# A change to a kernel

A Trainium2 kernel in raw Bass. Each change is traced through the code before it is run; then its result is given, and at the end why.

## The inputs

The reference program's inputs, by name, type and shape:

~~~text
L0_attn_x: float32 [4, 1024, 512]
L0_attn_qn_g: float32 [512]
L0_attn_qn_b: float32 [512]
L0_attn_kvn_g: float32 [512]
L0_attn_kvn_b: float32 [512]
L0_attn_Wq: float32 [512, 512]
L0_attn_bq: float32 [512]
L0_attn_Wkv: float32 [512, 1024]
L0_attn_bkv: float32 [1024]
L0_attn_Wo: float32 [512, 512]
L0_attn_bo: float32 [512]
L0_attn_ln_g: float32 [32]
L0_attn_ln_b: float32 [32]
L0_ffn_w_gate: float32 [2048, 512]
L0_ffn_w_up: float32 [2048, 512]
L0_ffn_w_down: float32 [512, 2048]
L0_c: float32 [4, 512]
L0_wmod: float32 [512, 3072]
~~~

## The kernel

This version passes the check below. Parts that the changes do not touch are left out, as marked.

~~~python
from contextlib import ExitStack
import numpy as np
import concourse.bass as bass
from concourse import mybir
F32 = mybir.dt.float32
F32R = mybir.dt.float32r
ALU = mybir.AluOpType
ACT = mybir.ActivationFunctionType
AX = mybir.AxisListType
P = 128
B = 4
C = 1024
DM = 512
H = 16
HD = DM // H
HID = 2048
KC = DM // P
TB = C // P
NT = B * TB
EPS = 1e-5
MASKED = -1e30
GROUPS = H // 4
# ... lines 23 to 36 left out
    last = max(lag for _, lag in stages)
# ... lines 38 to 53 left out
def stagger_from(eng, periods, length, stages):
    last = max(lag for _, lag in stages)
    assert last <= length
    for u in range(length):
        for stage, lag in stages:
            if u >= lag:
                stage(0, u - lag)
    with eng.Fori(1, periods) as b:
        for u in range(length):
            for stage, lag in stages:
                stage(b, u - lag)
    for u in range(last):
# ... lines 66 to 74 stand in the diff
    with ExitStack() as ctx:
        def sb(name, shape, dt=F32):
            return ctx.enter_context(nc.sbuf_tensor(name, shape, dt))
        def sem(name):
            return ctx.enter_context(nc.semaphore(name))
# ... lines 80 to 88 stand in the diff
        brow = sb("brow", [1, 3 * DM])
        brow_in = sb("brow_in", [1, 3 * DM])
# ... lines 91 to 104 stand in the diff
            for n, v in enumerate((args["qn_g_cols"], args["kvn_g_cols"])):
                sp.dma_start(gains[:, n, :], v).then_inc(row_in, 16)
            for n, v in enumerate((args["qn_b_cols"], args["kvn_b_cols"])):
                sp.dma_start(shifts[:, n, :], v).then_inc(row_in, 16)
# ... lines 109 to 118 stand in the diff
            sp.wait_ge(bias_out, 32)
            sp.dma_start(bias2[:].bitcast(F32), scratch["bias"].ap()).then_inc(bias_back, 16)
            sp.wait_ge(bias_back, 16)
        @block.scalar
        def _(act):
            act.dma_start(w[:, :, 0:DM], args["wq"].rearrange("(k p) n -> p k n", p=P)).then_inc(w_in, 16)
            act.dma_start(w[:, :, DM:], args["wkv"].rearrange("(k p) n -> p k n", p=P)).then_inc(w_in, 16)
            act.wait_ge(c_in, 16)
            act.activation(c_silu[:], c_sb[:], ACT.Silu).then_inc(silu_done, 1)
            for k in range(KC):
                act.wait_ge(folded, 2 * k + 2)
                act.activation(wqkv_hi[:, k, :], w[:, k, :], ACT.Copy).then_inc(hi_done, 1)
        @block.tensor
        def _(pe):
            pe.wait_ge(w_in, 32)
            pe.wait_ge(row_in, 16 * 7)
            for m in range(3):
                for k in range(KC):
                    last = pe.matmul(ps_bias[:, m, :], shifts[:, min(m, 1), k:k + 1], w[:, k, m * DM:(m + 1) * DM],
# ... lines 138 to 150 stand in the diff
            dve.wait_ge(bias_mm, 1)
            dve.tensor_tensor(brow[:], ps_bias[:].rearrange("p m n -> p (m n)"), brow_in[:], ALU.add).then_inc(bias_step, 1)
            for k in range(KC):
                for n, (lo, hi) in enumerate(((0, DM), (DM, 3 * DM))):
                    dve.tensor_scalar(w[:, k, lo:hi], w[:, k, lo:hi], gains[:, n, k:k + 1], None, ALU.mult).then_inc(folded, 1)
            dve.wait_ge(bias_step, 1)
            dve.tensor_copy(bhi[:, 0:3 * DM], brow[:])
            dve.tensor_copy(bhi[:, 3 * DM:], bo_in[:]).then_inc(bias_step, 1)
# ... lines 159 to 180 stand in the diff
            return ctx.enter_context(nc.sbuf_tensor(name, shape, dt))
        def sem(name):
            return ctx.enter_context(nc.semaphore(name))
        ident = sb("a_ident", [P, P])
        ones2 = sb("ones2", [2, P], F32R)
        ones2_f = sb("ones2_f", [2, P])
        cos_t = sb("cos_t", [P, TB, HD])
        sin_t = sb("sin_t", [P, TB, HD])
        mod1 = sb("mod1", [P, B, 2, DM])
# ... lines 190 to 194 left out
        mv = sb("a_mv", [P, 4, 2, 2])
        sd = sb("a_sd", [P, 4, 2])
        rs = sb("a_rs", [P, 4, 2])
        ms2 = sb("a_ms2", [P, 8])
        ms2h = sb("a_ms2h", [P, 8])
# ... lines 200 to 206 left out
        vsum = sb("a_vsum", [P, 4, 2 * H])
        den = sb("a_den", [P, 4, 2 * H])
        rec = sb("a_rec", [P, 4, 2 * H])
        fac = sb("a_fac", [P, 4, 2 * H])
        eps = sb("a_eps", [P, 1])
        spots = sb("a_spots", [1, 8])
# ... lines 213 to 220 stand in the diff
        stored = [sem(f"a_stored{j}") for j in range(4)]
        block = ctx.enter_context(nc.Block())
# ... lines 223 to 237 stand in the diff
                row = scratch["qkv"][bass.ds(b * TB + t, 1)].rearrange("a p n -> p (a n)")
                sp.dma_start(row[:, 0:2 * DM], t2[:, t % 4]).then_inc(stored[t % 4], 16)
                sp.dma_start(row[:, 2 * DM:], v[:, t % 4]).then_inc(stored[t % 4], 16)
            stagger(sp, B, TB, [(load, 0), (store, 8)])
            for j in range(4):
                sp.wait_ge(stored[j], 32 * NT // 4)
# ... lines 244 to 251 stand in the diff
                pool.tensor_tensor(h[:, t % 4], h[:, t % 4], m[:, bass.ds(b * (2 * DM), DM)], ALU.add).then_inc(s["h_ready"], 1)
            def rotate(b, t):
                pool.wait_ge(s["turns_ready"], done(b, t))
                pool.tensor_tensor(t1[:, t % 4], t1[:, t % 4], t2[:, t % 4], ALU.add).then_inc(s["rotated"], 1)
            def centre(b, t):
                pool.wait_ge(s["means"], done(b, t))
                pool.tensor_tensor(t2[:, t % 4].rearrange("p (h d) -> p h d", d=HD), t1[:, t % 4].rearrange("p (h d) -> p h d", d=HD),
                                   hmean[:, t % 4].unsqueeze(2).broadcast_to([P, 2 * H, HD]), ALU.add).then_inc(s["centred"], 1)
            def norm_heads(b, t):
# ... lines 261 to 273 stand in the diff
                dve.wait_ge(x_in[t % 4], b * (16 * TB // 4) + 16 * (t // 4 + 1))
                dve.bn_stats(stats[:, t % 4, 0], x[:, t % 4]).then_inc(s["st1"], 1)
                pause(nc, dve, spots[:, 2:3], None, s["st1"], done(b, t))
                dve.bn_aggr(mv[:, t % 4, 0], stats[:, t % 4, 0]).then_inc(s["mv1"], 1)
# ... lines 278 to 283 stand in the diff
                m = mod1[:].rearrange("p b a n -> p (b a n)")
                dve.scalar_tensor_tensor(out=h[:, t % 4], in0=x[:, t % 4], scalar=mv[:, t % 4, 0, 0:1], in1=m[:, bass.ds(b * (2 * DM) + DM, DM)],
                                         op0=ALU.subtract, op1=ALU.mult).then_inc(s["xh"], 1)
            def stat_h(b, t):
# ... lines 288 to 291 left out
            def norm_h(b, t):
# ... lines 293 to 295 left out
                dve.wait_ge(s["rs2"], done(b, t))
                dve.tensor_scalar(hn[:, t % 4], h[:, t % 4], mv[:, t % 4, 1, 0:1], rs[:, t % 4, 1:2],
                                  ALU.subtract, ALU.mult).then_inc(s["hn_ready"], 1)
            def low(b, t):
# ... lines 300 to 305 stand in the diff
                qk2 = psQ[:, t % 2, 0:2 * DM].rearrange("p (h i e) -> p h i e", i=HD // 2, e=2)
                o2 = t2[:, t % 4].rearrange("p (h i e) -> p h i e", i=HD // 2, e=2)
                sn = sin_t[:, t].rearrange("p (i e) -> p i e", e=2)
                dve.tensor_tensor(t1[:, t % 4].rearrange("p (h d) -> p h d", d=HD), qk,
                                  cos_t[:, t].unsqueeze(1).broadcast_to([P, 2 * H, HD]), ALU.mult)
                for e in range(2):
                    last = dve.tensor_tensor(o2[:, :, :, e], qk2[:, :, :, 1 - e],
                                             sn[:, :, e].unsqueeze(1).broadcast_to([P, 2 * H, HD // 2]), ALU.mult)
                last.then_inc(s["turns_ready"], 1)
            def means(b, t):
                dve.wait_ge(s["rotated"], done(b, t))
                r = t1[:, t % 4].rearrange("p (h d) -> p h d", d=HD)
                dve.tensor_reduce(hsum[:, t % 4], r, AX.X, ALU.add).then_inc(s["sums"], 1)
                dve.wait_ge(s["sums"], done(b, t))
                dve.tensor_scalar(hmean[:, t % 4], hsum[:, t % 4], -1.0 / HD, None, ALU.mult).then_inc(s["means"], 1)
# ... lines 321 to 330 stand in the diff
        def _(act):
            act.wait_ge(s["consts"], 2)
            def root_x(b, t):
                act.wait_ge(s["mv1"], done(b, t))
# ... lines 335 to 350 left out
            def take_v(b, t):
                act.wait_ge(s["qkv_mm"], done(b, t))
                at_least(act, stored[t % 4], b * (32 * TB // 4) + 32 * (t // 4))
                act.activation(v[:, t % 4], psQ[:, t % 2, 2 * DM:], ACT.Copy).then_inc(s["v_ready"], 1)
            def square_heads(b, t):
# ... lines 356 to 367 stand in the diff
                at_least(pe, s["lo_ready"], done(b, t - 2))
                for k in range(KC):
                    last = pe.transpose(psT[:, t % 2, k * P:(k + 1) * P], hn[:, t % 4, k * P:(k + 1) * P], ident[:])
                last.then_inc(s["turned"], 1)
            def product(b, t):
# ... lines 373 to 375 left out
                for m in range(3):
                    out = psQ[:, t % 2, m * DM:(m + 1) * DM]
                    cols = slice(m * DM, (m + 1) * DM)
                    pe.matmul(out, ones2[:], bias2[:, cols], start=True, stop=False)
                    for k in range(KC):
                        hi = hT_hi[:, t % 2, k * P:(k + 1) * P]
                        pe.matmul(out, hi, wqkv_hi[:, k, cols], start=False, stop=False)
                        pe.matmul(out, hi, wqkv_lo[:, k, cols], start=False, stop=False)
                        last = pe.matmul(out, hT_lo[:, t % 2, k * P:(k + 1) * P], wqkv_hi[:, k, cols],
# ... lines 385 to 387 left out
def attention_stage(nc, args, scratch):
    NG = B * GROUPS
    HALF = TB // 2
    W = HALF * P
    ROWS = 3 * HD
    NR = ROWS + 2
    PEAKS = [(j, t, n) for j in range(4) for t in range(TB) for n in range(t // HALF + 1)]
    BLOCKS = [(half, kb) for half in range(2) for kb in range((half + 1) * HALF)]
    U = len(PEAKS)
    assert U == 4 * len(BLOCKS)
    NW = len(BLOCKS)
    LEN = GROUPS * U
    PREP_LAG = 34
    PREP_STEPS = (0, 3, 6, 9)
    STACK_STEPS = (10, 13, 16, 19)
    MAX_LAG = PREP_LAG + 18
# ... lines 404 to 406 left out
    SUM_LAG = WEIGH_LAG + 2
    TAKE_LAG = SUM_LAG
    STORE_LAG = TAKE_LAG + 20
    with ExitStack() as ctx:
        def sb(name, shape, dt=F32):
            return ctx.enter_context(nc.sbuf_tensor(name, shape, dt))
        def sem(name):
            return ctx.enter_context(nc.semaphore(name))
        ident = sb("b_ident", [P, P])
# ... lines 416 to 422 left out
        whole = sb("b_whole", [P, W])
        ln = sb("b_ln", [P, 2])
        ln_q = sb("b_ln_q", [P, 2])
        stack = sb("b_stack", [P, GROUPS, 2, 4, C], F32R)
        top = sb("b_top", [P, 2, 2, 4 * TB])
        least = sb("b_least", [P, 4 * TB])
# ... lines 429 to 431 left out
        sums = sb("b_sums", [P, 2, C])
        few = sb("b_few", [P, 2, C // HD])
        att = sb("b_att", [P, 2, C])
        psA = ctx.enter_context(nc.psum_tensor("b_psA", [P, 3, W], F32))
        psB = ctx.enter_context(nc.psum_tensor("b_psB", [P, 2, W], F32))
# ... lines 437 to 443 stand in the diff
        stack_in = [sem(f"b_stack_in{j}") for j in range(4)]
        stored = sem("b_stored")
        still = sb("b_still", [1, 1])
        spots = sb("b_spots", [1, 2, 4])
        block = ctx.enter_context(nc.Block())
        def place(u):
# ... lines 450 to 461 stand in the diff
            def load(b, u):
                g, hg, w = place(u)
                if w == 0:
                    at_least(sp, s["turned"], count(b, g, 4))
# ... lines 466 to 488 left out
            def store(b, u):
                g, hg, w = place(u)
                if w == U - 1:
                    sp.wait_ge(s["scaled"], count(b, g, 1, 1))
                    sp.dma_start(scratch["att"][hg * P:(hg + 1) * P, bass.ds((b + g // GROUPS) * C, C)], att[:, hg % 2]).then_inc(stored, 16)
            stagger_from(sp, B, LEN, [(load, 0), (lay_peaks, TURN_LAG + 1), (load_v, EXP_LAG - 8), (lay_stacks, PREP_LAG), (store, STORE_LAG)])
# ... lines 495 to 501 stand in the diff
                pool.wait_ge(s["k_ones"], 1 + hg)
# ... lines 503 to 516 stand in the diff
                    for j in range(4):
# ... lines 518 to 530 stand in the diff
                if w in PREP_STEPS:
                    n = PREP_STEPS.index(w)
                    if n == 0:
                        pe.wait_ge(s["qk_in"], count(b, g, 32, 32))
                    at_least(pe, s["whole"], count(b, g, 4, n))
                    at_least(pe, s["peaks_copied"], count(b, g, 1, -1))
                    for t in range(HALF):
                        last = pe.transpose(psM[:, t * P:(t + 1) * P], land[:, 1 - n // 2, (n % 2) * HALF + t], ident[:])
                    last.then_inc(s["turned"], 1)
            def score(b, u):
# ... lines 541 to 545 left out
                lo, hi = n * W, min((n + 1) * W, (t + 1) * P)
                last = hi == (t + 1) * P
                mm = pe.matmul(psA[:, w % 3, 0:hi - lo], stack[0:ROWS, hg, 1, j, t * P:(t + 1) * P],
                               stack[0:ROWS, hg, 0, j, lo:hi], start=True, stop=True)
                if last:
                    mm = pe.matmul(psA[:, w % 3, hi - lo - P:hi - lo], ident_r[:], mask_r[:], start=False, stop=True,
                                   skip_group_check=True)
                mm.then_inc(s["scored"], 1)
# ... lines 554 to 560 stand in the diff
                g, hg, w = place(u)
                half, kb = BLOCKS[w // 4]
                j = w % 4
                if w == 0:
# ... lines 565 to 568 left out
                cols = slice(0, (half + 1) * W - first * P)
# ... lines 570 to 574 left out
            def weigh(b, u, summing):
# ... lines 576 to 578 left out
                half, kb = BLOCKS[w // 4]
# ... lines 580 to 587 left out
                for j in range(4):
                    rows = slice(j * HD, (j + 1) * HD)
                    mm = pe.matmul(out[rows, (first - half * HALF) * P:W], ones[:] if summing else v[:, hg % 2, kb, rows],
                                   probT[:, (w // 4) % 3, j, 0:(half + 1) * W - first * P],
                                   start=(kb == 0), stop=(kb == (half + 1) * HALF - 1), skip_group_check=True)
                mm.then_inc(s["summed" if summing else "weighed"], 1)
            stagger_from(pe, B, LEN, [(turn_peaks, TURN_LAG), (prepare, PREP_LAG), (score, MAX_LAG), (shift, EXP_LAG),
# ... lines 595 to 607 stand in the diff
                g, hg, w = place(u)
                if w in PREP_STEPS:
                    n = PREP_STEPS.index(w)
                    dve.wait_ge(s["hi_done"], count(b, g, 4, n + 1))
                    hi, lo = [halves[:, m, (n % 2) * W:(n % 2 + 1) * W] for m in ((3, 1) if n // 2 else (0, 2))]
                    dve.tensor_tensor(lo, whole[:], hi.bitcast(F32), ALU.subtract).then_inc(s["lo_done"], 1)
            def peak(b, u):
# ... lines 615 to 618 left out
                dve.tensor_reduce(top[:, hg % 2, n, j * TB + t:j * TB + t + 1], psA[:, w % 3, 0:width], AX.X, ALU.max,
                                  negate=True).then_inc(s["maxed"], 1)
            def gather(b, u):
                g, hg, w = place(u)
# ... lines 623 to 640 stand in the diff
                g, hg, w = place(u)
                if w in PREP_STEPS:
                    n = PREP_STEPS.index(w)
                    c = ln if n < 2 else ln_q
# ... lines 645 to 654 left out
            def exponent(b, u):
                g, hg, w = place(u)
                half, kb = BLOCKS[w // 4]
# ... lines 658 to 680 left out
def project_stage(nc, args, scratch, w_hi, w_lo):
    PIECE = HID // 4
    with ExitStack() as ctx:
        def sb(name, shape, dt=F32):
            return ctx.enter_context(nc.sbuf_tensor(name, shape, dt))
        def sem(name):
            return ctx.enter_context(nc.semaphore(name))
        ident = sb("p_ident", [P, P])
# ... lines 689 to 695 left out
        at = sb("p_at", [P, 4, KC, P])
        at_hi = sb("p_at_hi", [P, 2, KC, P], F32R)
        at_lo = sb("p_at_lo", [P, 2, KC, P], F32R)
        x = sb("p_x", [P, 4, DM])
        gated = sb("p_gated", [P, 2, DM])
        x1 = sb("p_x1", [P, 4, DM])
        xh = sb("p_xh", [P, 2, DM])
        stats = sb("p_stats", [P, 4, 6])
        mv = sb("p_mv", [P, 4, 2])
        sd = sb("p_sd", [P, 4])
        rs = sb("p_rs", [P, 4])
        h2 = sb("p_h2", [P, 4, KC, P])
        spots = sb("p_spots", [1, 4])
# ... lines 709 to 715 stand in the diff
        x_in = [sem(f"p_x_in{j}") for j in range(4)]
        x1_out = [sem(f"p_x1_out{j}") for j in range(4)]
        h2_out = [sem(f"p_h2_out{j}") for j in range(4)]
        piece_in = [sem(f"p_piece_in{j}") for j in range(2)]
        block = ctx.enter_context(nc.Block())
        def done(b, t):
            return b * TB + (t + 1)
# ... lines 723 to 725 left out
        def _(sp):
            sp.dma_start(x1[:], args["wo"].rearrange("(k p) n -> p k n", p=P)).then_inc(s["wo_in"], 16)
            sp.dma_start(bias2[:].bitcast(F32), scratch["bias"][:, 3 * DM:]).then_inc(s["wo_in"], 16)
            def load(b, t):
                at_least(sp, s["at_lo"], done(b, t - 4))
                at_least(sp, s["x1"], done(b, t - 4))
                src = scratch["att"].ap().rearrange("(k p) n -> p k n", p=P)
                sp.dma_start(at[:, t % 4], src[:, :, bass.ds(b * C + t * P, P)]).then_inc(at_in[t % 4], 16)
                sp.dma_start(x[:, t % 4], args["x"][bass.ds(b * TB + t, 1)].rearrange("a p n -> p (a n)")).then_inc(x_in[t % 4], 16)
            def store(b, t):
                sp.wait_ge(s["x1"], done(b, t))
                sp.dma_start(scratch["x1"][bass.ds(b * TB + t, 1)].rearrange("a p n -> p (a n)"), x1[:, t % 4]).then_inc(x1_out[t % 4], 16)
            def store_h2(b, t):
                sp.wait_ge(s["h2_ready"], done(b, t))
                dst = scratch["h2"].ap().rearrange("(k p) n -> p k n", p=P)
                sp.dma_start(dst[:, :, bass.ds(b * C + t * P, P)], h2[:, t % 4]).then_inc(h2_out[t % 4], 16)
            stagger(sp, B, TB, [(load, 0), (store, 3), (store_h2, 5)])
            for j in range(4):
                sp.wait_ge(x1_out[j], 16 * NT // 4)
# ... lines 745 to 751 stand in the diff
                for n in range(2):
                    with nc.allow_non_contiguous_dma(reason="a few columns"):
                        pool.dma_start(mod2[:, n, b], scratch["mod"][b, 3 + n, :].rearrange("(k p) -> p k", p=P)).then_inc(s["mod_in"], 16)
            PIECES = [(k, m, h) for k in range(KC) for m in range(2) for h in range(4)]
            def load_piece(n):
                k, m, h = PIECES[n]
                at_least(pool, s["piece_lo"], n - 1)
                src = args["wu_t" if m else "wg_t"][k * P:(k + 1) * P, h * PIECE:(h + 1) * PIECE]
                pool.dma_start(wland[:, n % 2], src).then_inc(piece_in[n % 2], 16)
            load_piece(0)
            for n, (k, m, h) in enumerate(PIECES):
                if n + 1 < len(PIECES):
                    load_piece(n + 1)
                cols = slice(h * PIECE, (h + 1) * PIECE)
# ... lines 766 to 770 left out
        def _(act):
            act.wait_ge(s["wo_in"], 32)
            act.activation(wo_hi[:], x1[:], ACT.Copy).then_inc(s["wo_step"], 1)
            act.wait_ge(s["consts"], 1)
            def high(b, t):
                act.wait_ge(at_in[t % 4], uses(b, t))
                at_least(act, s["projected"], done(b, t - 2))
                act.activation(at_hi[:, t % 2], at[:, t % 4], ACT.Copy).then_inc(s["at_hi"], 1)
            def root(b, t):
                act.wait_ge(s["mv"], done(b, t))
                act.activation(sd[:, t % 4:t % 4 + 1], mv[:, t % 4, 1:2], ACT.Sqrt, bias=eps[:, 0:1]).then_inc(s["sd"], 1)
            def modulate(b, t):
                at_least(act, h2_out[t % 4], uses(b, t - 4))
                pause(nc, act, spots[:, t % 2:t % 2 + 1], psT[0:1, t % 2, 0:1], s["turned"], done(b, t))
                for k in range(KC):
                    m = [mod2[:, n].rearrange("p b k -> p (b k)")[:, bass.ds(b * KC + k, 1)] for n in range(2)]
                    last = act.activation(h2[:, t % 4, k], psT[:, t % 2, k * P:(k + 1) * P], ACT.Identity, bias=m[0], scale=m[1])
                last.then_inc(s["h2_ready"], 1)
            act.wait_ge(s["mod_in"], 16 * 2 * B)
            stagger(act, B, TB, [(root, 3), (high, 0), (modulate, 4)])
        @block.vector
        def _(dve):
# ... lines 793 to 795 left out
            dve.tensor_copy(ones2[:], xh[0:2, 0, 0:P]).then_inc(s["consts"], 1)
            dve.wait_ge(s["consts"], 2)
            dve.wait_ge(s["wo_step"], 1)
            dve.tensor_tensor(wo_lo[:], x1[:], wo_hi[:].bitcast(F32), ALU.subtract).then_inc(s["wo_step"], 1)
# ... lines 800 to 802 left out
                dve.tensor_tensor(at_lo[:, t % 2], at[:, t % 4], at_hi[:, t % 2].bitcast(F32), ALU.subtract).then_inc(s["at_lo"], 1)
# ... lines 804 to 806 left out
                dve.tensor_tensor(gated[:, t % 2], psP[:, t % 2], g, ALU.mult).then_inc(s["gated"], 1)
# ... lines 808 to 810 left out
                dve.tensor_tensor(x1[:, t % 4], gated[:, t % 2], x[:, t % 4], ALU.add).then_inc(s["x1"], 1)
# ... lines 812 to 815 left out
            def norm(b, t):
# ... lines 817 to 819 left out
                dve.wait_ge(s["rs"], done(b, t))
                dve.tensor_scalar(xh[:, t % 2], x1[:, t % 4], mv[:, t % 4, 0:1], rs[:, t % 4:t % 4 + 1],
                                  ALU.subtract, ALU.mult).then_inc(s["xh"], 1)
            dve.wait_ge(s["gate_in"], 16 * B)
# ... lines 824 to 830 stand in the diff
                pe.wait_ge(s["at_lo"], done(b, t))
                at_least(pe, s["gated"], done(b, t - 2))
                out = psP[:, t % 2]
                pe.matmul(out, ones2[:], bias2[:], start=True, stop=False)
                for k in range(KC):
                    pe.matmul(out, at_hi[:, t % 2, k], wo_hi[:, k], start=False, stop=False)
                    pe.matmul(out, at_hi[:, t % 2, k], wo_lo[:, k], start=False, stop=False)
                    last = pe.matmul(out, at_lo[:, t % 2, k], wo_hi[:, k], start=False, stop=(k == KC - 1))
                last.then_inc(s["projected"], 1)
            def turn(b, t):
                pe.wait_ge(s["xh"], done(b, t))
                at_least(pe, s["h2_ready"], done(b, t - 2))
                for k in range(KC):
                    last = pe.transpose(psT[:, t % 2, k * P:(k + 1) * P], xh[:, t % 2, k * P:(k + 1) * P], ident[:])
                last.then_inc(s["turned"], 1)
            stagger(pe, B, TB, [(project, 1), (turn, 3)])
def ffn_stage(nc, args, scratch, w_hi, w_lo, out):
# ... lines 848 to 850 left out
    with ExitStack() as ctx:
        def sb(name, shape, dt=F32):
            return ctx.enter_context(nc.sbuf_tensor(name, shape, dt))
        def sem(name):
            return ctx.enter_context(nc.semaphore(name))
# ... lines 856 to 866 left out
        scaled = sb("f_scaled", [P, 2, DM])
        x1 = sb("f_x1", [P, 4, DM])
# ... lines 869 to 872 left out
        psD = ctx.enter_context(nc.psum_tensor("f_psD", [P, 4, DM], F32))
# ... lines 874 to 879 left out
        block = ctx.enter_context(nc.Block())
        def done(i, c):
            return i * HC + (c + 1)
# ... lines 883 to 908 left out
        def _(pool):
            pool.memset(still[:], 0.0).then_inc(s["still"], 1)
            pool.wait_ge(s["still"], 1)
            def split_wd(i, c):
                at_least(pool, s["down"], done(i, c - 2))
                pause(nc, pool, spots[:, 0:1], still[:], wd_in[c % 2], i * (16 * HC // 2) + 16 * (c // 2 + 1))
                pool.tensor_scalar(wd_hi[:, c % 2], wd[:, c % 2], 1.0, 1.0, ALU.mult, ALU.mult).then_inc(s["wd_hi"], 1)
                pool.wait_ge(s["wd_hi"], done(i, c))
                pool.tensor_tensor(wd_lo[:, c % 2], wd[:, c % 2], wd_hi[:, c % 2].bitcast(F32), ALU.subtract).then_inc(s["wd_lo"], 1)
            stagger(pool, NB, HC, [(split_wd, 0)])
        @block.scalar
        def _(act):
            def split_h(i, c):
                if c == 0:
                    act.wait_ge(s["h_in"], 16 * i + 16)
                    at_least(act, s["up_mm"], HC * i)
                    for k in range(KC):
                        act.activation(hT_hi[:, k], land[:, k], ACT.Copy).then_inc(s["h_hi"], 1)
            def high(i, c):
                act.wait_ge(s["gu"], done(i, c))
                at_least(act, s["down"], done(i, c - 2))
                act.activation(gu_hi[:, c % 2], gu[:, c % 2], ACT.Copy).then_inc(s["gu_hi"], 1)
            def gated(i, c):
                act.wait_ge(s["gate_mm"], done(i, c))
                at_least(act, s["gu"], done(i, c - 2))
                act.activation(silu[:, c % 2], psG[:, c % 2], ACT.Silu).then_inc(s["silu"], 1)
            stagger(act, NB, HC, [(split_h, 0), (high, 1), (gated, 0)])
# ... lines 936 to 958 left out
                        dve.tensor_tensor(scaled[:, t % 2], psD[:, t], gate[:], ALU.mult).then_inc(s["scaled"], 1)
# ... lines 960 to 998 left out
def layer(nc, args, out):
    scratch = {
        "mod": nc.dram_tensor("mod_d", [B, 6, DM], F32),
        "bias": nc.dram_tensor("bias_d", [2, 4 * DM], F32),
        "qkv": nc.dram_tensor("qkv_d", [NT, P, 3 * DM], F32),
        "sums": nc.dram_tensor("sums_d", [2, 4, C], F32),
        "att": nc.dram_tensor("att_d", [DM, B * C], F32),
        "x1": nc.dram_tensor("x1_d", [NT, P, DM], F32),
        "h2": nc.dram_tensor("h2_d", [DM, B * C], F32),
    }
    with ExitStack() as ctx:
        with ExitStack() as inner:
            bias2 = inner.enter_context(nc.sbuf_tensor("bias2", [2, 4 * DM], F32R))
            wqkv_hi = inner.enter_context(nc.sbuf_tensor("wqkv_hi", [P, KC, 3 * DM], F32R))
            wqkv_lo = inner.enter_context(nc.sbuf_tensor("wqkv_lo", [P, KC, 3 * DM], F32R))
# ... lines 1014 to 1016 left out
        w_hi = ctx.enter_context(nc.sbuf_tensor("w_hi", [P, 2, KC, HID], F32R))
# ... lines 1018 to 1023 left out
    cos, sin = np.cos(ang), np.sin(ang)
# ... lines 1025 to 1032 left out
    cos, sin = rotary_tables()
# ... lines 1034 to 1042 left out
    arrays, args = {}, {}
    for name, value in data.items():
        arrays["in_" + name] = np.ascontiguousarray(value)
        args[name] = nc.dram_tensor("in_" + name, value.shape, F32, kind="ExternalInput").ap()
# ... lines 1047 to 1050 left out
~~~

## The check

Each version is built for the chip and then run in the instruction-level simulator with its race detector on. The run must end, and the outputs must be finite and agree with the reference within bounds. A version can fail by a data race, a semaphore race, a deadlock, NaN or inf, wrong values, a read of memory that it has not written, or a refusal by the build. The simulator fills memory that was never written with NaN and refuses most reads of bytes that still belong to an earlier tile. The race detector takes semaphore waits and drains, with what follows from them, as order. Queue order serves between TensorE's matmuls and transposes, except in the row-tile case below; on another engine it does not order a compute instruction's write after an earlier compute instruction's read, whatever the distance. It also counts as data races, when nothing orders them, two engines on one PSUM bank and 32-partition quadrant, reads included; two matmuls from different row tiles of one tiling mode into one bank and quadrant; and two Pool instructions in which different Q7 cores both read or both write the same 16 partitions, the cores being counted from each operand's start partition. A wait on an engine's compute instruction covers its earlier compute instructions. Most reads of SBUF or PSUM bytes last written under another tensor's name are refused, padding included.

## Change 1, to the kernel above

~~~diff
--- before.py
+++ after.py
@@ -66,9 +66,9 @@
         for stage, lag in stages:
             if u < lag:
                 stage(periods, u - lag)
-def make_identity(nc, pool, ident, zeroed, ready):
-    pool.memset(ident[:], 0.0).then_inc(zeroed, 1)
-    pool.wait_ge(zeroed, 1)
+def make_identity(nc, pool, ident, ready):
+    pool.memset(ident[:], 0.0).then_inc(ready, 1)
+    pool.wait_ge(ready, 1)
     pool.affine_select(out=ident[:], in_=ident[:], compare_op=ALU.not_equal, fill=1.0, base=0,
                        pattern=[[-1, P]], channel_multiplier=1).then_inc(ready, 1)
 def setup_stage(nc, args, scratch, wqkv_hi, wqkv_lo, bias2):
@@ -80,9 +80,9 @@
         c_sb = sb("c_sb", [P, KC, B])
         c_silu = sb("c_silu", [P, KC, B])
         wmod = sb("wmod", [P, KC, 6 * DM])
-        rows = sb("mod_rows", [B, 6, DM])
-        sign = sb("sign", [B, 2, DM])
-        size = sb("size", [B, 2, DM])
+        rows = sb("mod_rows", [P, 2, DM])
+        sign = sb("sign", [P, DM])
+        size = sb("size", [P, DM])
         w = sb("w_in", [P, KC, 3 * DM])
         gains = sb("gains", [P, 2, KC])
         shifts = sb("shifts", [P, 2, KC])
@@ -91,14 +91,17 @@
         bo_in = sb("bo_in", [1, DM])
         bhi = sb("bhi", [1, 4 * DM], F32R)
         blo = sb("blo", [1, 4 * DM], F32R)
-        ps_mod = ctx.enter_context(nc.psum_tensor("ps_mod", [B, 4, DM], F32))
+        ps_mod = ctx.enter_context(nc.psum_tensor("ps_mod", [P, 2, DM], F32))
         ps_bias = ctx.enter_context(nc.psum_tensor("ps_bias", [1, 3, DM], F32))
-        c_in, wmod_in, w_in, row_in = sem("c_in"), sem("wmod_in"), sem("w_in_s"), sem("row_in")
+        c_in, w_in, row_in = sem("c_in"), sem("w_in_s"), sem("row_in")
+        wmod_in = [sem(f"wmod_in{n}") for n in range(2)]
         silu_done, mod_mm, bias_mm = sem("silu_done"), sem("mod_mm"), sem("bias_mm")
         rows_copied, rows_step = sem("rows_copied"), sem("rows_step")
-        folded, hi_done, lo_done = sem("folded"), sem("whi_done"), sem("wlo_done")
+        folded, hi_done = sem("folded"), sem("whi_done")
         bias_step, rows_out, bias_out, bias_back = sem("bias_step"), sem("rows_out"), sem("bias_out"), sem("bias_back")
         block = ctx.enter_context(nc.Block())
+        def place(m):
+            return slice(m % 4 * HD, m % 4 * HD + B), m // 4
         @block.sync
         def _(sp):
             sp.dma_start(c_sb[:], args["c_cols"]).then_inc(c_in, 16)
@@ -109,10 +112,15 @@
             sp.dma_start(brow_in[:, 0:DM], args["bq"].rearrange("(a n) -> a n", a=1)).then_inc(row_in, 16)
             sp.dma_start(brow_in[:, DM:], args["bkv"].rearrange("(a n) -> a n", a=1)).then_inc(row_in, 16)
             sp.dma_start(bo_in[:], args["bo"].rearrange("(a n) -> a n", a=1)).then_inc(row_in, 16)
-            sp.dma_start(wmod[:], args["wmod"].rearrange("(k p) n -> p k n", p=P)).then_inc(wmod_in, 16)
-            sp.wait_ge(rows_step, 4)
-            sp.dma_start(scratch["mod"].ap(), rows[:]).then_inc(rows_out, 16)
-            sp.wait_ge(rows_out, 16)
+            for n, cols in enumerate((slice(0, 4 * DM), slice(4 * DM, 6 * DM))):
+                sp.dma_start(wmod[:, :, cols], args["wmod"].rearrange("(k p) n -> p k n", p=P)[:, :, cols]).then_inc(wmod_in[n], 16)
+            sp.wait_ge(rows_copied, 6)
+            for m in (0, 1, 3, 4, 2, 5):
+                if m == 2:
+                    sp.wait_ge(rows_step, 8)
+                at, n = place(m)
+                sp.dma_start(scratch["mod"][:, m, :], rows[at, n]).then_inc(rows_out, 16)
+            sp.wait_ge(rows_out, 16 * 6)
             sp.wait_ge(bias_step, 3)
             sp.dma_start(scratch["bias"][0:1, :], bhi[:].bitcast(F32)).then_inc(bias_out, 16)
             sp.dma_start(scratch["bias"][1:2, :], blo[:].bitcast(F32)).then_inc(bias_out, 16)
@@ -138,13 +146,13 @@
                                      start=(k == 0), stop=(k == KC - 1))
             last.then_inc(bias_mm, 1)
             pe.wait_ge(silu_done, 1)
-            pe.wait_ge(wmod_in, 16)
-            for m in range(6):
-                if m >= 4:
-                    pe.wait_ge(rows_copied, m - 3)
-                for k in range(KC):
-                    last = pe.matmul(ps_mod[:, m % 4, :], c_silu[:, k, :], wmod[:, k, m * DM:(m + 1) * DM],
-                                     start=(k == 0), stop=(k == KC - 1))
+            for n, ms in enumerate((range(4), range(4, 6))):
+                pe.wait_ge(wmod_in[n], 16)
+                for kc in range(KC):
+                    for m in ms:
+                        at, _ = place(m)
+                        last = pe.matmul(ps_mod[at, n], c_silu[:, kc, :], wmod[:, kc, m * DM:(m + 1) * DM],
+                                         start=(kc == 0), stop=(kc == KC - 1), skip_group_check=True)
                 last.then_inc(mod_mm, 1)
         @block.vector
         def _(dve):
@@ -159,22 +167,29 @@
             dve.wait_ge(bias_step, 2)
             dve.tensor_tensor(blo[:, 0:3 * DM], brow[:], bhi[:, 0:3 * DM].bitcast(F32), ALU.subtract)
             dve.tensor_tensor(blo[:, 3 * DM:], bo_in[:], bhi[:, 3 * DM:].bitcast(F32), ALU.subtract).then_inc(bias_step, 1)
-            for k in range(KC):
+            for m in range(6):
+                dve.wait_ge(mod_mm, m // 4 + 1)
+                at, n = place(m)
+                dve.tensor_scalar(rows[at, n], ps_mod[at, n], 1.0 if m % 3 == 1 else 0.0, None, ALU.add).then_inc(rows_copied, 1)
+            dve.wait_ge(rows_copied, 6)
+            for g, m in enumerate((2, 5)):
+                at, n = place(m)
+                dve.tensor_scalar(sign[at], rows[at, n], 0.0, 2.0, ALU.is_ge, ALU.mult)
+                dve.tensor_scalar(size[at], rows[at, n], -1.0, None, ALU.mult).then_inc(rows_step, 1)
+                dve.wait_ge(rows_step, 4 * g + 1)
+                dve.tensor_tensor(size[at], size[at], rows[at, n], ALU.max).then_inc(rows_step, 1)
+                dve.wait_ge(rows_step, 4 * g + 2)
+                dve.tensor_scalar(size[at], size[at], 0.25, None, ALU.max).then_inc(rows_step, 1)
+                dve.wait_ge(rows_step, 4 * g + 3)
+                dve.scalar_tensor_tensor(out=rows[at, n], in0=sign[at], scalar=-1.0, in1=size[at], op0=ALU.add, op1=ALU.mult).then_inc(rows_step, 1)
+            for k in range(KC // 2):
                 dve.wait_ge(hi_done, k + 1)
-                dve.tensor_tensor(wqkv_lo[:, k, :], w[:, k, :], wqkv_hi[:, k, :].bitcast(F32), ALU.subtract).then_inc(lo_done, 1)
-            for m in range(6):
-                dve.wait_ge(mod_mm, m + 1)
-                dve.tensor_scalar(rows[:, m, :], ps_mod[:, m % 4, :], 1.0 if m % 3 == 1 else 0.0, None, ALU.add).then_inc(rows_copied, 1)
-            gates = rows[:].rearrange("b (a m) n -> b a m n", m=3)[:, :, 2, :]
-            dve.wait_ge(rows_copied, 6)
-            dve.tensor_scalar(sign[:], gates, 0.0, 2.0, ALU.is_ge, ALU.mult)
-            dve.tensor_scalar(size[:], gates, -1.0, None, ALU.mult).then_inc(rows_step, 1)
-            dve.wait_ge(rows_step, 1)
-            dve.tensor_tensor(size[:], size[:], gates, ALU.max).then_inc(rows_step, 1)
-            dve.wait_ge(rows_step, 2)
-            dve.tensor_scalar(size[:], size[:], 0.25, None, ALU.max).then_inc(rows_step, 1)
-            dve.wait_ge(rows_step, 3)
-            dve.scalar_tensor_tensor(out=gates, in0=sign[:], scalar=-1.0, in1=size[:], op0=ALU.add, op1=ALU.mult).then_inc(rows_step, 1)
+                dve.tensor_tensor(wqkv_lo[:, k, :], w[:, k, :], wqkv_hi[:, k, :].bitcast(F32), ALU.subtract)
+        @block.gpsimd
+        def _(pool):
+            for k in range(KC // 2, KC):
+                pool.wait_ge(hi_done, k + 1)
+                pool.tensor_tensor(wqkv_lo[:, k, :], w[:, k, :], wqkv_hi[:, k, :].bitcast(F32), ALU.subtract)
 def qkv_stage(nc, args, scratch, wqkv_hi, wqkv_lo, bias2):
     with ExitStack() as ctx:
         def sb(name, shape, dt=F32):
@@ -213,8 +228,8 @@
         still = sb("a_still", [1, 1])
         psT = ctx.enter_context(nc.psum_tensor("a_psT", [P, 2, DM], F32))
         psQ = ctx.enter_context(nc.psum_tensor("a_psQ", [P, 2, 3 * DM], F32))
-        names = ("const_in zeroed ident_ready consts x_read st1 mv1 sd1 rs1 xh scaled h_ready ssq st2 mv2 sd2 rs2 hn_ready "
-                 "turned hi_ready lo_ready qkv_mm v_ready turns_ready rotated sums means centred squared var_sum den_ready "
+        names = ("mod_in0 mod_in turn_in ident_ready consts st1 mv1 sd1 rs1 xh scaled h_ready ssq st2 mv2 sd2 rs2 hn_ready "
+                 "turned hi_ready lo_ready qkv_mm v_ready turns_ready rotated sums means centred squared "
                  "rec_ready fac_ready qk_ready").split()
         s = {n: sem("a_" + n) for n in names}
         x_in = [sem(f"a_x_in{j}") for j in range(4)]
@@ -223,15 +238,23 @@
         TBn = TB
         def done(b, t):
             return b * TBn + (t + 1)
+        def thrice(b, t, n):
+            return b * (3 * TBn) + (3 * t + n)
         @block.sync
         def _(sp):
-            sp.dma_start(cos_t[:], args["cos"].rearrange("(t p) d -> p t d", p=P)).then_inc(s["const_in"], 16)
-            sp.dma_start(sin_t[:], args["sin"].rearrange("(t p) d -> p t d", p=P)).then_inc(s["const_in"], 16)
-            for b in range(B):
-                sp.dma_start(mod1[:, b], scratch["mod"][b, 0:2, :].unsqueeze(0).broadcast_to([P, 2, DM])).then_inc(s["const_in"], 16)
+            def load_mod(b):
+                src = scratch["mod"][b, 0:2, :].unsqueeze(0).broadcast_to([P, 2, DM])
+                sp.dma_start(mod1[:, b], src).then_inc(s["mod_in" if b else "mod_in0"], 16)
+            load_mod(0)
             def load(b, t):
                 at_least(sp, s["xh"], done(b, t - 4))
                 sp.dma_start(x[:, t % 4], args["x"][bass.ds(b * TB + t, 1)].rearrange("a p n -> p (a n)")).then_inc(x_in[t % 4], 16)
+                if isinstance(b, int) and b == 0 and t == 1:
+                    sp.dma_start(cos_t[:], args["cos"].rearrange("(t p) d -> p t d", p=P)).then_inc(s["turn_in"], 16)
+                    sp.dma_start(sin_t[:], args["sin"].rearrange("(t p) d -> p t d", p=P)).then_inc(s["turn_in"], 16)
+                if isinstance(b, int) and b == 0 and t == 3:
+                    for later in range(1, B):
+                        load_mod(later)
             def store(b, t):
                 sp.wait_ge(s["qk_ready"], done(b, t))
                 sp.wait_ge(s["v_ready"], done(b, t))
@@ -244,8 +267,8 @@
         @block.gpsimd
         def _(pool):
             pool.memset(still[:], 0.0)
-            make_identity(nc, pool, ident, s["zeroed"], s["ident_ready"])
-            pool.wait_ge(s["ident_ready"], 1)
+            make_identity(nc, pool, ident, s["ident_ready"])
+            pool.wait_ge(s["ident_ready"], 2)
             def shift_x(b, t):
                 pause(nc, pool, spots[:, 4 + t % 4:5 + t % 4], still[:], s["scaled"], done(b, t))
                 m = mod1[:].rearrange("p b a n -> p (b a n)")
@@ -261,13 +284,11 @@
                 pool.wait_ge(s["fac_ready"], done(b, t))
                 r = t2[:, t % 4].rearrange("p (h d) -> p h d", d=HD)
                 pool.tensor_tensor(r, r, fac[:, t % 4].unsqueeze(2).broadcast_to([P, 2 * H, HD]), ALU.mult).then_inc(s["qk_ready"], 1)
-            pool.wait_ge(s["const_in"], 16 * 6)
             stagger(pool, B, TB, [(shift_x, 1), (norm_heads, 8), (rotate, 5), (centre, 6)])
         @block.vector
         def _(dve):
             dve.memset(ones2_f[:], 1.0).then_inc(s["consts"], 1)
             dve.memset(eps[:], EPS).then_inc(s["consts"], 1)
-            dve.wait_ge(s["const_in"], 16 * 6)
             dve.wait_ge(s["consts"], 2)
             dve.tensor_copy(ones2[:], ones2_f[:]).then_inc(s["consts"], 1)
             def stat_x(b, t):
@@ -278,6 +299,10 @@
             def norm_x(b, t):
                 dve.wait_ge(s["sd1"], done(b, t))
                 dve.reciprocal(rs[:, t % 4, 0:1], sd[:, t % 4, 0:1]).then_inc(s["rs1"], 1)
+                if isinstance(b, int) and t == 0:
+                    dve.wait_ge(s["mod_in0"], 16)
+                elif t == 0:
+                    dve.wait_ge(s["mod_in"], 16 * (B - 1))
                 at_least(dve, s["hn_ready"], done(b, t - 4))
                 at_least(dve, s["ssq"], done(b, t - 4))
                 dve.wait_ge(s["rs1"], done(b, t))
@@ -300,6 +325,8 @@
                 dve.wait_ge(s["hi_ready"], done(b, t))
                 dve.tensor_tensor(hT_lo[:, t % 2], psT[:, t % 2], hT_hi[:, t % 2].bitcast(F32), ALU.subtract).then_inc(s["lo_ready"], 1)
             def turn(b, t):
+                if isinstance(b, int) and b == 0 and t == 0:
+                    dve.wait_ge(s["turn_in"], 32)
                 dve.wait_ge(s["qkv_mm"], done(b, t))
                 at_least(dve, stored[t % 4], b * (32 * TB // 4) + 32 * (t // 4))
                 qk = psQ[:, t % 2, 0:2 * DM].rearrange("p (h d) -> p h d", d=HD)
@@ -321,10 +348,10 @@
             def spread(b, t):
                 dve.wait_ge(s["squared"], done(b, t))
                 dve.tensor_reduce(vsum[:, t % 4], t1[:, t % 4].rearrange("p (h d) -> p h d", d=HD), AX.X, ALU.add)
-                dve.tensor_scalar(ms2h[:, t:t + 1], ms2[:, t:t + 1], 1.0 / HD, None, ALU.mult).then_inc(s["var_sum"], 1)
-                dve.wait_ge(s["var_sum"], done(b, t))
-                dve.tensor_scalar(den[:, t % 4], vsum[:, t % 4], ms2h[:, t:t + 1], EPS, ALU.mult, ALU.add).then_inc(s["den_ready"], 1)
-                dve.wait_ge(s["den_ready"], done(b, t))
+                dve.tensor_scalar(ms2h[:, t:t + 1], ms2[:, t:t + 1], 1.0 / HD, None, ALU.mult).then_inc(s["rec_ready"], 1)
+                dve.wait_ge(s["rec_ready"], thrice(b, t, 1))
+                dve.tensor_scalar(den[:, t % 4], vsum[:, t % 4], ms2h[:, t:t + 1], EPS, ALU.mult, ALU.add).then_inc(s["rec_ready"], 1)
+                dve.wait_ge(s["rec_ready"], thrice(b, t, 2))
                 dve.reciprocal(rec[:, t % 4], den[:, t % 4]).then_inc(s["rec_ready"], 1)
             stagger(dve, B, TB, [(norm_h, 3), (norm_x, 1), (stat_h, 2), (stat_x, 0), (turn, 5), (low, 3), (means, 6), (spread, 7)])
         @block.scalar
@@ -356,12 +383,12 @@
                 act.wait_ge(s["centred"], done(b, t))
                 act.activation(t1[:, t % 4], t2[:, t % 4], ACT.Square).then_inc(s["squared"], 1)
             def factor(b, t):
-                act.wait_ge(s["rec_ready"], done(b, t))
+                act.wait_ge(s["rec_ready"], thrice(b, t, 3))
                 act.activation(fac[:, t % 4], rec[:, t % 4], ACT.Sqrt, scale=ms2[:, t:t + 1]).then_inc(s["fac_ready"], 1)
             stagger(act, B, TB, [(scale_x, 1), (high, 3), (root_h, 2), (root_x, 0), (take_v, 5), (square_h, 2), (square_heads, 6), (factor, 7)])
         @block.tensor
         def _(pe):
-            pe.wait_ge(s["ident_ready"], 1)
+            pe.wait_ge(s["ident_ready"], 2)
             pe.wait_ge(s["consts"], 3)
             def turn_h(b, t):
                 pe.wait_ge(s["hn_ready"], done(b, t))
@@ -437,7 +464,7 @@
         psM = ctx.enter_context(nc.psum_tensor("b_psM", [P, W], F32))
         psO = ctx.enter_context(nc.psum_tensor("b_psO", [P, W], F32))
         psL = ctx.enter_context(nc.psum_tensor("b_psL", [P, W], F32))
-        names = ("mask_in ln_in ln_ready whole zeroed ident_ready consts k_ones qk_in v_in turned hi_done lo_done scored maxed least peak_hi peaks_ready "
+        names = ("mask_in ln_ready whole ident_ready consts k_ones qk_in v_in turned hi_done lo_done scored maxed peaks_ready "
                  "peaks_turned peaks_copied peaks_in shifted expd weighed summed taken sums_out few_in inverted few_out "
                  "wide_in scaled").split()
         s = {n: sem("b_" + n) for n in names}
@@ -450,12 +477,14 @@
             return u // U, u // U % GROUPS, u % U
         def count(b, g, n, more=0):
             return b * (GROUPS * n) + (g * n + more)
+        def very_last(b, u):
+            return isinstance(b, int) and b * GROUPS + u // U == NG - 1
         @block.sync
         def _(sp):
             sp.dma_start(mask[:], args["mask"]).then_inc(s["mask_in"], 16)
             for j in range(4):
                 for n, name in enumerate(("ln_g", "ln_b")):
-                    sp.dma_start(ln[j * HD:(j + 1) * HD, n:n + 1], args[name].rearrange("(d a) -> d a", a=1)).then_inc(s["ln_in"], 16)
+                    sp.dma_start(ln[j * HD:(j + 1) * HD, n:n + 1], args[name].rearrange("(d a) -> d a", a=1)).then_inc(s["mask_in"], 16)
             def rows_of(b, g):
                 src = scratch["qkv"].ap().rearrange("(b t) p n -> b p t n", t=TB)
                 return src[bass.ds(b + g // GROUPS, 1)].rearrange("a p t n -> p (a t) n")
@@ -495,7 +524,7 @@
             sp.wait_ge(stored, 16 * NG)
         @block.gpsimd
         def _(pool):
-            make_identity(nc, pool, ident, s["zeroed"], s["ident_ready"])
+            make_identity(nc, pool, ident, s["ident_ready"])
             pool.memset(still[:], 0.0)
             pool.memset(ones[:], 1.0).then_inc(s["k_ones"], 1)
             for hg in range(GROUPS):
@@ -503,14 +532,14 @@
                 pool.memset(stack[ROWS:NR, hg, 0].bitcast(F32), 1.0).then_inc(s["k_ones"], 1)
             def invert(b, u):
                 g, hg, w = place(u)
-                if w == U - 1:
+                if w == U - 1 and not very_last(b, u):
                     pause(nc, pool, spots[:, hg % 2, 0:1], still[:], s["taken"], count(b, g, 2, 2))
                     pool.dma_start(scratch["sums"][0], sums[0:P:HD, hg % 2]).then_inc(s["sums_out"], 16)
                     pause(nc, pool, spots[:, hg % 2, 1:2], still[:], s["sums_out"], count(b, g, 16, 16))
                     pool.dma_start(few[:, 0], scratch["sums"][0].rearrange("j (a c) -> (j a) c", c=C // HD)).then_inc(s["few_in"], 16)
             def widen(b, u):
                 g, hg, w = place(u)
-                if w == U - 1:
+                if w == U - 1 and not very_last(b, u):
                     pause(nc, pool, spots[:, hg % 2, 2:3], still[:], s["inverted"], count(b, g, 1, 1))
                     pool.dma_start(scratch["sums"][1].rearrange("j (a c) -> (j a) c", c=C // HD), few[:, 1]).then_inc(s["few_out"], 16)
                     pause(nc, pool, spots[:, hg % 2, 3:4], still[:], s["few_out"], count(b, g, 16, 16))
@@ -518,13 +547,13 @@
                         pool.dma_start(sums[j * HD:(j + 1) * HD, hg % 2], scratch["sums"][1, j:j + 1].broadcast_to([HD, C])).then_inc(s["wide_in"], 16)
             def scale(b, u):
                 g, hg, w = place(u)
-                if w == U - 1:
+                if w == U - 1 and not very_last(b, u):
                     pool.wait_ge(s["wide_in"], count(b, g, 64, 64))
                     pool.tensor_tensor(att[:, hg % 2], att[:, hg % 2], sums[:, hg % 2], ALU.mult).then_inc(s["scaled"], 1)
             stagger_from(pool, B, LEN, [(invert, TAKE_LAG), (widen, TAKE_LAG + 8), (scale, TAKE_LAG + 16)])
         @block.tensor
         def _(pe):
-            pe.wait_ge(s["ident_ready"], 1)
+            pe.wait_ge(s["ident_ready"], 2)
             pe.wait_ge(s["consts"], 4)
             def prepare(b, u):
                 g, hg, w = place(u)
@@ -554,7 +583,7 @@
             def turn_peaks(b, u):
                 g, hg, w = place(u)
                 if w == U - 1:
-                    pe.wait_ge(s["peaks_ready"], count(b, g, 1, 1))
+                    pe.wait_ge(s["peaks_ready"], count(b, g, 3, 3))
                     pe.wait_ge(s["whole"], min(count(b, g, 4, 8), 4 * NG) if isinstance(b, int) else count(b, g, 4, 8))
                     pe.transpose(psM[:, 0:P], peaks[:], ident[:]).then_inc(s["peaks_turned"], 1)
             def shift(b, u):
@@ -595,13 +624,12 @@
                                  (lambda b, u: weigh(b, u, False), WEIGH_LAG), (lambda b, u: weigh(b, u, True), SUM_LAG)])
         @block.vector
         def _(dve):
-            dve.wait_ge(s["mask_in"], 16)
+            dve.wait_ge(s["mask_in"], 16 * 9)
             dve.tensor_copy(mask_r[:], mask[:]).then_inc(s["consts"], 1)
-            dve.wait_ge(s["ident_ready"], 1)
+            dve.wait_ge(s["ident_ready"], 2)
             dve.tensor_copy(ident_r[:], ident[:]).then_inc(s["consts"], 1)
             dve.memset(top[:], 3.0e38).then_inc(s["consts"], 1)
             dve.memset(peaks[:], 0.0).then_inc(s["consts"], 1)
-            dve.wait_ge(s["ln_in"], 16 * 8)
             dve.tensor_scalar(ln_q[:], ln[:], float(HD) ** -0.5, None, ALU.mult).then_inc(s["ln_ready"], 1)
             dve.wait_ge(s["consts"], 4)
             def low(b, u):
@@ -623,18 +651,32 @@
                 if w == U - 1:
                     dve.wait_ge(s["maxed"], count(b, g, U, w + 1))
                     at_least(dve, s["peaks_turned"], count(b, g, 1))
-                    dve.tensor_tensor(least[:], top[:, hg % 2, 0], top[:, hg % 2, 1], ALU.min).then_inc(s["least"], 1)
-                    dve.wait_ge(s["least"], count(b, g, 1, 1))
+                    dve.tensor_tensor(least[:], top[:, hg % 2, 0], top[:, hg % 2, 1], ALU.min).then_inc(s["peaks_ready"], 1)
+                    dve.wait_ge(s["peaks_ready"], count(b, g, 3, 1))
                     hi = peaks[:, 0:4 * TB]
-                    dve.tensor_copy(hi.bitcast(F32R), least[:]).then_inc(s["peak_hi"], 1)
-                    dve.wait_ge(s["peak_hi"], count(b, g, 1, 1))
+                    dve.tensor_copy(hi.bitcast(F32R), least[:]).then_inc(s["peaks_ready"], 1)
+                    dve.wait_ge(s["peaks_ready"], count(b, g, 3, 2))
                     dve.tensor_tensor(peaks[:, 4 * TB:8 * TB].bitcast(F32R), least[:], hi, ALU.subtract).then_inc(s["peaks_ready"], 1)
             def invert(b, u):
                 g, hg, w = place(u)
-                if w == U - 1:
+                if w == U - 1 and not very_last(b, u):
                     dve.wait_ge(s["few_in"], count(b, g, 16, 16))
                     dve.reciprocal(few[:, 1], few[:, 0]).then_inc(s["inverted"], 1)
-            stagger_from(dve, B, LEN, [(invert, TAKE_LAG + 7), (low, PREP_LAG), (peak, MAX_LAG), (gather, MAX_LAG)])
+            def finish(b, u):
+                g, hg, w = place(u)
+                half, kb = BLOCKS[w // 4]
+                if very_last(b, u) and w % 4 == 3 and kb == (half + 1) * HALF - 1:
+                    cols = slice(half * W, (half + 1) * W)
+                    dve.wait_ge(s["taken"], 2 * (NG - 1) + half + 1)
+                    dve.reciprocal(sums[:, hg % 2, cols], sums[:, hg % 2, cols]).then_inc(s["inverted"], 1)
+                    if half == 1:
+                        dve.wait_ge(s["scaled"], NG - 1)
+                        dve.wait_ge(stored, 16 * (NG - 1))
+                    dve.wait_ge(s["inverted"], NG - 1 + half + 1)
+                    last = dve.tensor_tensor(att[:, hg % 2, cols], att[:, hg % 2, cols], sums[:, hg % 2, cols], ALU.mult)
+                    if half == 1:
+                        last.then_inc(s["scaled"], 1)
+            stagger_from(dve, B, LEN, [(invert, TAKE_LAG + 7), (finish, TAKE_LAG), (low, PREP_LAG), (peak, MAX_LAG), (gather, MAX_LAG)])
         @block.scalar
         def _(act):
             def high(b, u):
@@ -709,7 +751,7 @@
         wland = sb("p_wland", [P, 2, PIECE])
         psP = ctx.enter_context(nc.psum_tensor("p_psP", [P, 2, DM], F32))
         psT = ctx.enter_context(nc.psum_tensor("p_psT", [P, 2, DM], F32))
-        names = ("wo_in gate_in mod_in zeroed ident_ready consts wo_step at_hi at_lo projected gated x1 st mv sd rs xh turned "
+        names = ("wo_in gate_in mod_in ident_ready consts wo_step at_hi at_lo projected gated x1 st mv sd rs xh turned "
                  "h2_ready piece_hi piece_lo ones").split()
         s = {n: sem("p_" + n) for n in names}
         at_in = [sem(f"p_at_in{j}") for j in range(4)]
@@ -745,7 +787,7 @@
                 sp.wait_ge(h2_out[j], 16 * NT // 4)
         @block.gpsimd
         def _(pool):
-            make_identity(nc, pool, ident, s["zeroed"], s["ident_ready"])
+            make_identity(nc, pool, ident, s["ident_ready"])
             for b in range(B):
                 pool.dma_start(gate[:, b], scratch["mod"][b, 2, :].unsqueeze(0).broadcast_to([P, DM])).then_inc(s["gate_in"], 16)
             for b in range(B):
@@ -824,7 +866,7 @@
             stagger(dve, B, TB, [(low, 0), (residual, 2), (norm, 3)])
         @block.tensor
         def _(pe):
-            pe.wait_ge(s["ident_ready"], 1)
+            pe.wait_ge(s["ident_ready"], 2)
             pe.wait_ge(s["consts"], 2)
             pe.wait_ge(s["wo_step"], 2)
             def project(b, t):
~~~

### Trace

1. Hunks in order.
- make_identity: `zeroed` merged into `ready` (1 after the memset, 2 after affine_select).
- Setup buffers: `rows` [P,2,DM], `sign` and `size` [P,DM], `ps_mod` [P,2,DM] (2 banks), `wmod_in` as two semaphores, `lo_done` gone, new `place`.
- Setup SP: wmod in two DMAs, mod rows stored in six.
- Setup PE: column-tiled mod matmuls.
- Setup DVE and Pool: row work moved ahead, wqkv_lo shared with Pool.
- qkv: `const_in` split into `mod_in0`, `mod_in`, `turn_in`; `rec_ready` counts three per tile.
- Attention: `ln_in` merged into `mask_in`, `peaks_ready` three per group, new `finish` for the last group.
- Project: ident wait 2.

2. Identity. The memset gives 1 and Pool waits 1, so affine_select follows it and gives 2. Printed readers wait 2: qkv Pool and PE, attention PE and DVE, project PE. Only Pool increments, so no other increment can meet the 1.

3. Setup matmuls. place(0..3) gives partitions 0, 32, 64, 96 in bank 0; place(4), place(5) give 0 and 32 in bank 1. Do interleaved groups over kc clear each other through `start=(kc == 0)`? The Trainium skill's PSUM page says the clear covers one bank times the quadrants written, and groups in different quadrants are independent. Each m owns a quadrant, M is 4, and K is the full 128 rows, so row tiles do not differ. Starts 0/32/64/96 match the column tiles, as in the kernel's `out[rows, ...]` matmuls. The group check is skipped.

4. mod_mm. It is incremented after the last matmul of m=3, then of m=5. The DVE waits `m // 4 + 1`: 1,1,1,1,2,2. While the DVE reads bank 0, PE writes bank 1, so no collision. PSUM use is 2+3 banks; SBUF falls (rows from 12288 to 4096 bytes a partition).

5. Gates. m=2 sits at partitions 64..67, n=0; m=5 at 32..35, n=1. For g=0 the waits are 1, 2, 3 and the last op gives 4; for g=1 they are 5, 6, 7 and it gives 8. `sign` carries no increment but precedes the `size` op that does. The final write to rows follows the waited read by `ALU.max`. Both SBUF inputs of each op start in one quadrant. SP stores m=0,1,3,4 after rows_copied 6, on bytes disjoint from the gates, and stores 2 and 5 after rows_step 8. rows_out must reach 96 from six DMAs, which fits.

6. wmod. PE waits the first DMA's 16 for columns 0..4·DM and the second's for the rest. Two separate semaphores keep partial completions apart.

7. wqkv_lo. The DVE does k=0,1 and Pool k=2,3, each after `hi_done` k+1. ACT waited `folded` 2k+2, so w is final. Pool writing F32R by subtraction is the form `wd_lo` already uses, and no operand is in PSUM. These last instructions carry no increment: who orders them before the qkv PE reads? The old printed code never waited on `lo_done`, but rows_step after it on the DVE covered it. Across stages no semaphore is shared: wqkv_hi, written by ACT, is read by PE in the next block. So the block boundary must order engines; whether it drains an unincremented tail is builder behaviour not printed. This remains a residual risk.

8. qkv constants. The DVE waits mod_in0 16 in norm_x at t=0 of the integer period, before the instruction that reads mod1. Pool's shift_x waits `scaled`, which comes after `xh`, hence after mod1. Later batches wait mod_in 48, the full sum of three DMAs. `turn` waits turn_in 32, also a full sum, before cos and sin, which only the DVE reads. The body of `stagger` is left out. The guards need an integer first period, and indices such as `ms2[:, t:t + 1]` suggest t stays in 0..7. SP issues cos and sin at load t=1 and the other mod1 rows at t=3, neither waiting on a consumer of those bytes, so no cycle.

9. rec_ready. Tile 0: 1, 2, 3; tile 1: 4, 5, 6; last (b=3, t=7): 72+21+3=96. Every increment is the DVE's, and each step waits its predecessor. ACT waits `thrice(b, t, 3)`. vsum has no increment, but it precedes the first. den is rewritten at t+4 after later waits cover the earlier reciprocal's count.

10. mask_in: 1+8 DMAs make 144, and the DVE waits `16 * 9`. ln_q follows. peaks_ready: group 0 gives 1, 2, 3 and turn_peaks waits 3; group 15 waits 48. The next `least` write waits peaks_turned, which PE gave after all three.

11. finish, reach. U=48, LEN=192, NG=16. The tail calls stage(4, negative). Group 15 half 0 ends at w=15, u=159, which is −33 in the tail: g=−1, hg=3, 16−1=15, true. Half 1 is −1, w=47. Does the loop with register b=3 reach u=159 instead? That needs TAKE_LAG below 33, yet a group's exponentials follow its peaks (MAX_LAG=52 plus a group), so the tail has it. For w=47 any positive lag puts it in the tail, so Pool's three skips agree.

12. finish, counts. taken: 31 and 32, against the old `count(b, g, 2, 2)`=32 for group 15. inverted: 15 from groups 0..14, since invert for group 14 is at step 143+TAKE+7, before 159+TAKE; then 16 and 17, as waited. scaled: Pool gives 15 and the DVE the 16th. Can SP's wait for 15 be met by the DVE's increment? `dve.wait_ge(s["scaled"], NG - 1)` and the wait on `stored` 240 order it after SP's wait and Pool's increment. Does that wait cycle? Group 14's store needs Pool and DVE work at earlier steps; none needs finish.

13. finish, data. The DVE works on columns of one half after ACT's `taken`; ACT's other half is disjoint. The reciprocal is waited before the multiply. Half 0's multiply is covered by half 1's increment, and SP waits 16. All 128 rows of `sums` are now used, where formerly only every 32nd was. The PE fills 32 rows per head with `ones[:]`; ACT's copy is left out, but a compute operand must step one partition row, so a full copy is what fits.

14. Weighing. No printed line fails. The riskiest new access is finish's in-place reuse of `sums` and `att`, ordered by taken, inverted, scaled and stored. Doubts that remain: the unincremented wqkv_lo tail at the block's end, the hidden ACT copy, and hidden uses of removed semaphores. The forecast is a pass.

Verdict before the run: it passes the check (chance of passing: 77 in 100).

### Result

The version passed the check.

## Why change 1 passed

A near version failed with a semaphore race:

~~~text
SemaphoreRace: DVE (I-8496) increments semaphore 183:b_scaled from 15 to 16 and is not ordered after SP (I-2880)'s wait for it >= 15, which can be met by Pool (I-3058) (incremented it to 15) and also by this update: on hardware the wait may pass after either.
~~~

From that version to this one:

~~~diff
--- before.py
+++ after.py
@@ -670,4 +670,7 @@
                     dve.wait_ge(s["taken"], 2 * (NG - 1) + half + 1)
                     dve.reciprocal(sums[:, hg % 2, cols], sums[:, hg % 2, cols]).then_inc(s["inverted"], 1)
+                    if half == 1:
+                        dve.wait_ge(s["scaled"], NG - 1)
+                        dve.wait_ge(stored, 16 * (NG - 1))
                     dve.wait_ge(s["inverted"], NG - 1 + half + 1)
                     last = dve.tensor_tensor(att[:, hg % 2, cols], att[:, hg % 2, cols], sums[:, hg % 2, cols], ALU.mult)
~~~

The likeliest place to break is the second producer that the change gives to `b_scaled`. Pool's `scale` skips the last group, so Pool brings the semaphore to 15 and the DVE's `finish` brings it to 16. SP's `store` for group 14 waits for 15, and Pool's first 14 increments with an unordered one of the DVE also make 15.

The near version lacked the two waits under `if half == 1:`. Its message names this pair: DVE (I-8496) raising 15 to 16 unordered after SP (I-2880)'s wait, which Pool (I-3058) should meet. The rule comes from the message: the wait may pass after either update.

The added `dve.wait_ge(stored, 16 * (NG - 1))` asks for 240, that is 15 stores of 16. The fifteenth store is issued only after SP's wait for 15 has passed, so the DVE's increment follows that wait. `dve.wait_ge(s["scaled"], NG - 1)` also puts it after Pool's increment to 15. Neither wait closes a cycle: group 14's invert, widen, scale and store come at earlier steps and need nothing from half 1 of `finish`.

In the kernel before the change, Pool alone incremented `scaled`. What the race would do on a chip was not run. As the message describes it, SP could store group 14's `att` before Pool scaled it.

The trace in hindsight. Step 12 decided it: it asked whether SP's wait for 15 could be met by the DVE's increment and closed it with `stored` 240, which is the pair in the near version's message. Step 7 rested on the block boundary ordering the unincremented `wqkv_lo` tail; the pass shows that the checker accepts it. Step 8 rested on the left-out body of `stagger`, step 11 inferred the size of TAKE_LAG, and step 13 guessed ACT's full copy of `sums`; the pass agrees with all three under simulation. Hidden uses of removed semaphores are settled too, since the kernel built and ran.

To carry over. When a change hands the last increment of a counted semaphore to another engine, check every earlier wait on it: the new increment must come after that waiter has passed, for instance by waiting on a completion the waiter issues afterwards, or after the increments that the wait counted.
